# Batch split into five unequal groups, with a new gather pacing table and a re-timed static schedule for the tensor and scalar engines

A Trainium2 kernel in raw Bass, reviewed for correctness before it was run.

## The reference

~~~python
import numpy as np
import jax
import jax.numpy as jnp
def _softmax(x, axis=-1):
    return jax.nn.softmax(x, axis=axis)
def _gelu(x):
    return jax.nn.gelu(x, approximate=True)
def _silu(x):
    return jax.nn.silu(x)
def _sigmoid(x):
    return jax.nn.sigmoid(x)
def _layernorm(x, axis=-1, eps=1e-05):
    m = jnp.mean(x, axis=axis, keepdims=True)
    v = jnp.var(x, axis=axis, keepdims=True)
    return (x - m) / jnp.sqrt(v + eps)
def _scatter_add(tgt, idx, src, axis=0):
    return tgt.at[idx].add(src)
def _segment_sum(src, seg, n):
    return jax.ops.segment_sum(src, seg, n)
kernel_name = 'mk_dlrm_tower_d1_rec_r8_325c94'
def setup_inputs(seed: int=0):
    np.random.seed(seed)
    _w = jnp.asarray
    def _rec_inputs():
        import jax
        import jax.numpy as jnp
        _tk = jax.random.key(seed)
        dense_ctx = jax.random.normal(jax.random.fold_in(_tk, 190), (2048, 16), jnp.float32)
        ids = jnp.stack([jax.random.randint(jax.random.fold_in(_tk, 200 + f), (2048,), 0, v, jnp.int32) for f, v in enumerate([12500, 1250, 1250, 125000, 1250, 12500, 125000, 1000, 1000, 125000, 12500, 1250, 12500, 1250, 1000, 1250, 1250, 1250, 1250, 1250, 1000, 1000, 1250, 1000, 1250, 12500, 12500, 1250, 1250, 12500, 1250, 1000, 1000, 1000, 1000, 1250, 1250, 1000, 1000, 1250])], axis=1)
        tbl_0 = 0.05 * jax.random.normal(jax.random.fold_in(_tk, 500 + 0), (12500, 64), jnp.float32)
        tbl_1 = 0.05 * jax.random.normal(jax.random.fold_in(_tk, 500 + 1), (1250, 64), jnp.float32)
        tbl_2 = 0.05 * jax.random.normal(jax.random.fold_in(_tk, 500 + 2), (1250, 64), jnp.float32)
        tbl_3 = 0.05 * jax.random.normal(jax.random.fold_in(_tk, 500 + 3), (125000, 64), jnp.float32)
        tbl_4 = 0.05 * jax.random.normal(jax.random.fold_in(_tk, 500 + 4), (1250, 64), jnp.float32)
        tbl_5 = 0.05 * jax.random.normal(jax.random.fold_in(_tk, 500 + 5), (12500, 64), jnp.float32)
        tbl_6 = 0.05 * jax.random.normal(jax.random.fold_in(_tk, 500 + 6), (125000, 64), jnp.float32)
        tbl_7 = 0.05 * jax.random.normal(jax.random.fold_in(_tk, 500 + 7), (1000, 64), jnp.float32)
        tbl_8 = 0.05 * jax.random.normal(jax.random.fold_in(_tk, 500 + 8), (1000, 64), jnp.float32)
        tbl_9 = 0.05 * jax.random.normal(jax.random.fold_in(_tk, 500 + 9), (125000, 64), jnp.float32)
        tbl_10 = 0.05 * jax.random.normal(jax.random.fold_in(_tk, 500 + 10), (12500, 64), jnp.float32)
        tbl_11 = 0.05 * jax.random.normal(jax.random.fold_in(_tk, 500 + 11), (1250, 64), jnp.float32)
        tbl_12 = 0.05 * jax.random.normal(jax.random.fold_in(_tk, 500 + 12), (12500, 64), jnp.float32)
        tbl_13 = 0.05 * jax.random.normal(jax.random.fold_in(_tk, 500 + 13), (1250, 64), jnp.float32)
        tbl_14 = 0.05 * jax.random.normal(jax.random.fold_in(_tk, 500 + 14), (1000, 64), jnp.float32)
        tbl_15 = 0.05 * jax.random.normal(jax.random.fold_in(_tk, 500 + 15), (1250, 64), jnp.float32)
        tbl_16 = 0.05 * jax.random.normal(jax.random.fold_in(_tk, 500 + 16), (1250, 64), jnp.float32)
        tbl_17 = 0.05 * jax.random.normal(jax.random.fold_in(_tk, 500 + 17), (1250, 64), jnp.float32)
        tbl_18 = 0.05 * jax.random.normal(jax.random.fold_in(_tk, 500 + 18), (1250, 64), jnp.float32)
        tbl_19 = 0.05 * jax.random.normal(jax.random.fold_in(_tk, 500 + 19), (1250, 64), jnp.float32)
        tbl_20 = 0.05 * jax.random.normal(jax.random.fold_in(_tk, 500 + 20), (1000, 64), jnp.float32)
        tbl_21 = 0.05 * jax.random.normal(jax.random.fold_in(_tk, 500 + 21), (1000, 64), jnp.float32)
        tbl_22 = 0.05 * jax.random.normal(jax.random.fold_in(_tk, 500 + 22), (1250, 64), jnp.float32)
        tbl_23 = 0.05 * jax.random.normal(jax.random.fold_in(_tk, 500 + 23), (1000, 64), jnp.float32)
        tbl_24 = 0.05 * jax.random.normal(jax.random.fold_in(_tk, 500 + 24), (1250, 64), jnp.float32)
        tbl_25 = 0.05 * jax.random.normal(jax.random.fold_in(_tk, 500 + 25), (12500, 64), jnp.float32)
        tbl_26 = 0.05 * jax.random.normal(jax.random.fold_in(_tk, 500 + 26), (12500, 64), jnp.float32)
        tbl_27 = 0.05 * jax.random.normal(jax.random.fold_in(_tk, 500 + 27), (1250, 64), jnp.float32)
        tbl_28 = 0.05 * jax.random.normal(jax.random.fold_in(_tk, 500 + 28), (1250, 64), jnp.float32)
        tbl_29 = 0.05 * jax.random.normal(jax.random.fold_in(_tk, 500 + 29), (12500, 64), jnp.float32)
        tbl_30 = 0.05 * jax.random.normal(jax.random.fold_in(_tk, 500 + 30), (1250, 64), jnp.float32)
        tbl_31 = 0.05 * jax.random.normal(jax.random.fold_in(_tk, 500 + 31), (1000, 64), jnp.float32)
        tbl_32 = 0.05 * jax.random.normal(jax.random.fold_in(_tk, 500 + 32), (1000, 64), jnp.float32)
        tbl_33 = 0.05 * jax.random.normal(jax.random.fold_in(_tk, 500 + 33), (1000, 64), jnp.float32)
        tbl_34 = 0.05 * jax.random.normal(jax.random.fold_in(_tk, 500 + 34), (1000, 64), jnp.float32)
        tbl_35 = 0.05 * jax.random.normal(jax.random.fold_in(_tk, 500 + 35), (1250, 64), jnp.float32)
        tbl_36 = 0.05 * jax.random.normal(jax.random.fold_in(_tk, 500 + 36), (1250, 64), jnp.float32)
        tbl_37 = 0.05 * jax.random.normal(jax.random.fold_in(_tk, 500 + 37), (1000, 64), jnp.float32)
        tbl_38 = 0.05 * jax.random.normal(jax.random.fold_in(_tk, 500 + 38), (1000, 64), jnp.float32)
        tbl_39 = 0.05 * jax.random.normal(jax.random.fold_in(_tk, 500 + 39), (1250, 64), jnp.float32)
        _rk = jax.random.fold_in(_tk, 7)
        W_top1 = 0.0354441 * jax.random.normal(jax.random.fold_in(_tk, 801), (796, 512), jnp.float32)
        W_top2 = 0.0441942 * jax.random.normal(jax.random.fold_in(_tk, 802), (512, 256), jnp.float32)
        W_top3 = 0.0625 * jax.random.normal(jax.random.fold_in(_tk, 803), (256, 1), jnp.float32)
        b_top1 = jnp.zeros((512,), jnp.float32)
        b_top2 = jnp.zeros((256,), jnp.float32)
        return (dense_ctx, ids, tbl_0, tbl_1, tbl_2, tbl_3, tbl_4, tbl_5, tbl_6, tbl_7, tbl_8, tbl_9, tbl_10, tbl_11, tbl_12, tbl_13, tbl_14, tbl_15, tbl_16, tbl_17, tbl_18, tbl_19, tbl_20, tbl_21, tbl_22, tbl_23, tbl_24, tbl_25, tbl_26, tbl_27, tbl_28, tbl_29, tbl_30, tbl_31, tbl_32, tbl_33, tbl_34, tbl_35, tbl_36, tbl_37, tbl_38, tbl_39, W_top1, b_top1, W_top2, b_top2, W_top3)
    dense_ctx, ids, tbl_0, tbl_1, tbl_2, tbl_3, tbl_4, tbl_5, tbl_6, tbl_7, tbl_8, tbl_9, tbl_10, tbl_11, tbl_12, tbl_13, tbl_14, tbl_15, tbl_16, tbl_17, tbl_18, tbl_19, tbl_20, tbl_21, tbl_22, tbl_23, tbl_24, tbl_25, tbl_26, tbl_27, tbl_28, tbl_29, tbl_30, tbl_31, tbl_32, tbl_33, tbl_34, tbl_35, tbl_36, tbl_37, tbl_38, tbl_39, W_top1, b_top1, W_top2, b_top2, W_top3 = _rec_inputs()
    def _L0_rec_setup():
        import jax, jax.numpy as jnp
        import numpy as np
        def _pair_indices(num_fields):
            i_idx, j_idx = np.triu_indices(num_fields, k=1)
            return (jnp.asarray(i_idx), jnp.asarray(j_idx))
        key = jax.random.key(seed)
        k1, k2 = jax.random.split(key)
        B, F, D = (256, 40, 64)
        P = F * (F - 1) // 2
        x = jax.random.normal(k1, (B, F, D), dtype=jnp.float32)
        W = jax.random.normal(k2, (P, D, D), dtype=jnp.float32) * (1.0 / np.sqrt(D))
        return {'x': x, 'W': W}
    _L0_rec_all = _L0_rec_setup()
    _L0_rec_in = {k: v for k, v in _L0_rec_all.items() if k in ('W',)}
    del _L0_rec_all
    return {'dense_ctx': dense_ctx, 'ids': ids, 'tbl_0': tbl_0, 'tbl_1': tbl_1, 'tbl_2': tbl_2, 'tbl_3': tbl_3, 'tbl_4': tbl_4, 'tbl_5': tbl_5, 'tbl_6': tbl_6, 'tbl_7': tbl_7, 'tbl_8': tbl_8, 'tbl_9': tbl_9, 'tbl_10': tbl_10, 'tbl_11': tbl_11, 'tbl_12': tbl_12, 'tbl_13': tbl_13, 'tbl_14': tbl_14, 'tbl_15': tbl_15, 'tbl_16': tbl_16, 'tbl_17': tbl_17, 'tbl_18': tbl_18, 'tbl_19': tbl_19, 'tbl_20': tbl_20, 'tbl_21': tbl_21, 'tbl_22': tbl_22, 'tbl_23': tbl_23, 'tbl_24': tbl_24, 'tbl_25': tbl_25, 'tbl_26': tbl_26, 'tbl_27': tbl_27, 'tbl_28': tbl_28, 'tbl_29': tbl_29, 'tbl_30': tbl_30, 'tbl_31': tbl_31, 'tbl_32': tbl_32, 'tbl_33': tbl_33, 'tbl_34': tbl_34, 'tbl_35': tbl_35, 'tbl_36': tbl_36, 'tbl_37': tbl_37, 'tbl_38': tbl_38, 'tbl_39': tbl_39, 'W_top1': W_top1, 'b_top1': b_top1, 'W_top2': W_top2, 'b_top2': b_top2, 'W_top3': W_top3, 'L0_rec_W': _L0_rec_in['W']}
def reference(dense_ctx, ids, tbl_0, tbl_1, tbl_2, tbl_3, tbl_4, tbl_5, tbl_6, tbl_7, tbl_8, tbl_9, tbl_10, tbl_11, tbl_12, tbl_13, tbl_14, tbl_15, tbl_16, tbl_17, tbl_18, tbl_19, tbl_20, tbl_21, tbl_22, tbl_23, tbl_24, tbl_25, tbl_26, tbl_27, tbl_28, tbl_29, tbl_30, tbl_31, tbl_32, tbl_33, tbl_34, tbl_35, tbl_36, tbl_37, tbl_38, tbl_39, W_top1, b_top1, W_top2, b_top2, W_top3, L0_rec_W):
    import jax
    import jax.numpy as jnp
    def _L0_rec_ref(x, W):
        import jax, jax.numpy as jnp
        import numpy as np
        def _pair_indices(num_fields):
            i_idx, j_idx = np.triu_indices(num_fields, k=1)
            return (jnp.asarray(i_idx), jnp.asarray(j_idx))
        B, F, D = x.shape
        i_idx, j_idx = _pair_indices(F)
        vi = x[:, i_idx, :]
        vj = x[:, j_idx, :]
        viW = jnp.einsum('bpd,pde->bpe', vi, W)
        out = jnp.einsum('bpe,bpe->bp', viW, vj)
        return out
    e = jnp.stack([tbl_0[ids[:, 0]], tbl_1[ids[:, 1]], tbl_2[ids[:, 2]], tbl_3[ids[:, 3]], tbl_4[ids[:, 4]], tbl_5[ids[:, 5]], tbl_6[ids[:, 6]], tbl_7[ids[:, 7]], tbl_8[ids[:, 8]], tbl_9[ids[:, 9]], tbl_10[ids[:, 10]], tbl_11[ids[:, 11]], tbl_12[ids[:, 12]], tbl_13[ids[:, 13]], tbl_14[ids[:, 14]], tbl_15[ids[:, 15]], tbl_16[ids[:, 16]], tbl_17[ids[:, 17]], tbl_18[ids[:, 18]], tbl_19[ids[:, 19]], tbl_20[ids[:, 20]], tbl_21[ids[:, 21]], tbl_22[ids[:, 22]], tbl_23[ids[:, 23]], tbl_24[ids[:, 24]], tbl_25[ids[:, 25]], tbl_26[ids[:, 26]], tbl_27[ids[:, 27]], tbl_28[ids[:, 28]], tbl_29[ids[:, 29]], tbl_30[ids[:, 30]], tbl_31[ids[:, 31]], tbl_32[ids[:, 32]], tbl_33[ids[:, 33]], tbl_34[ids[:, 34]], tbl_35[ids[:, 35]], tbl_36[ids[:, 36]], tbl_37[ids[:, 37]], tbl_38[ids[:, 38]], tbl_39[ids[:, 39]]], axis=1)
    z = _L0_rec_ref(e, L0_rec_W)
    z = z.reshape(z.shape[0], -1)
    h = jnp.concatenate([z, dense_ctx], axis=1)
    h = jnp.maximum(h @ W_top1 + b_top1, 0.0)
    h = jnp.maximum(h @ W_top2 + b_top2, 0.0)
    y = h @ W_top3
    return y
_drawn_inputs = setup_inputs
def setup_inputs(seed=0):
    import zlib
    import numpy as np
    out = dict(_drawn_inputs(seed))
    spreads = {'b_top1': (0.0, 0.1), 'b_top2': (0.0, 0.1)}
    factors = {}
    for name, (base, spread) in spreads.items():
        noise = np.random.default_rng([zlib.crc32(name.encode()), seed]).standard_normal(out[name].shape)
        drawn = base * np.exp(spread * noise) if base else spread * noise
        out[name] = jnp.asarray(drawn.astype(out[name].dtype))
    for name, factor in factors.items():
        out[name] = (out[name] * factor).astype(out[name].dtype)
    return out
~~~

## The kernel before

This version passed the check below.

~~~python
import concourse.bass as bass
import concourse.mybir as mybir
import numpy as np
from contextlib import ExitStack
B, F, D, DENSE = 2048, 40, 64, 16
N1, N2 = 512, 256
P128 = 128
GROUPS = 4
GB = B // GROUPS
TILES = GB // P128
PAIRS = F // 2
def unit_list():
    out = []
    for k in reversed(range(PAIRS)):
        out += [(k, jp) for jp in range(PAIRS - 1, k, -1)]
        if k % 2 == 0:
            out.append((k, k))
    return out
UNITS = unit_list()
NU = len(UNITS)
QUADS = NU // 2
ZT = 7
FIRST_QUADS = QUADS - 32 * (ZT // 2)
DENSE_ROW = 16
W_COLS = 2 * D
W_UNITS, W_SLOTS = 10, 3
W_LOADS = NU // W_UNITS
START = {}
for _n, (_k, _jp) in enumerate(UNITS):
    START.setdefault(_k, _n)
START[PAIRS - 1] = 0
def z_part(q):
    return (0, q) if q < FIRST_QUADS else (1 + (q - FIRST_QUADS) // 32, (q - FIRST_QUADS) % 32)
def part_end(p):
    return FIRST_QUADS + 32 * p
def z_place(block, half):
    part, at = z_part(block // 4)
    if part == 0:
        return 32 * (block % 4) + 2 * at + half, 0
    return 32 * (block % 4) + at, 2 * part - 1 + half
def unit_pairs(n):
    k, jp = UNITS[n]
    if k == jp:
        return [(0, 1, 2 * k, 2 * k + 1, False), (1, 0, 2 * k + 2, 2 * k + 3, True)]
    return [(b, h, 2 * k + b, 2 * jp + h, False) for b in range(2) for h in range(2)]
def z_slot(g, t):
    return ZT if t == 0 and g % 2 else t
U_SLOTS, P_SLOTS, STAGE_SLOTS = 3, 12, 6
BATCH = 4
PACE = 6.4
RAMP_UNITS, UNITS_PER_PAIR, PAIR_LEAD = 112, 10, 18
MLP_STEPS = N1 // P128 + N2 // P128 + 1
TOTAL = GROUPS * NU
def tr_at(m):
    g, r = divmod(m, PAIRS)
    if g == 0:
        first = START[PAIRS - 1 - r]
        return first - 0.5 + 0.01 * r if r < 9 else min(first - 4.5, PACE * m - 16)
    return RAMP_UNITS + UNITS_PER_PAIR * (m - PAIRS) + PAIR_LEAD + 0.3
def gather_after(m, i):
    if m < PAIRS:
        return 0
    return RAMP_UNITS + UNITS_PER_PAIR * (m - PAIRS) + i * UNITS_PER_PAIR // (2 * TILES)
def red_at(q):
    batch = 2 * q // BATCH
    return min((batch + 2) * BATCH - 0.5 + 0.0001 * (q % BATCH), TOTAL - 0.4 + 0.0001 * q)
def mlp_at(g, m):
    at = red_at((g + 1) * QUADS - 1)
    if g == GROUPS - 1:
        return at + 0.01 * (m + 1)
    return at + (m + 1) * BATCH + 0.1 + (BATCH if m >= 4 else 0) + (BATCH if m == 6 else 0)
def pe_order():
    steps = [(tr_at(m), ("tr", *divmod(m, PAIRS))) for m in range(GROUPS * PAIRS)]
    steps += [(n, ("main", *divmod(n, NU))) for n in range(TOTAL)]
    steps += [(red_at(q), ("red", *divmod(q, QUADS))) for q in range(GROUPS * QUADS)]
    steps += [(mlp_at(g, m), ("mlp", g, m)) for g in range(GROUPS) for m in range(MLP_STEPS)]
    return [s for _, s in sorted(steps, key=lambda x: x[0])]
PE_STEPS = pe_order()
U_USES = [s for s in PE_STEPS if s[0] != "red"]
U_AT = {s: k for k, s in enumerate(U_USES)}
ZP = 1 + ZT // 2
def act_order():
    steps = [(tr_at(m) + 0.001, ("v", *divmod(m, PAIRS))) for m in range(GROUPS * PAIRS)]
    steps += [(red_at(g * QUADS + part_end(p) - 1) + 0.001, ("z", g, p)) for g in range(GROUPS) for p in range(ZP)]
    steps += [(mlp_at(g, m) + 0.001, ("mlp", g, m)) for g in range(GROUPS) for m in range(MLP_STEPS)]
    return [s for _, s in sorted(steps, key=lambda x: x[0])]
def build(nc, ids, tables, dense_t, w_units, w1, b1, w2, b2, w3, y):
    fp32, i32 = mybir.dt.float32, mybir.dt.int32
    ALU = mybir.AluOpType
    ACT = mybir.ActivationFunctionType
    ctx = ExitStack()
    with ctx:
        def sb(name, shape, dt=fp32):
            return ctx.enter_context(nc.sbuf_tensor(name, shape, dt))
        def sem(name):
            return ctx.enter_context(nc.semaphore(name))
        V = sb("V", [P128, 2, PAIRS, GB])
        wf = sb("wf", [P128, W_SLOTS, W_UNITS * W_COLS])
        P = sb("P", [P128, P_SLOTS, 2, GB])
        z = sb("z", [P128, ZT + 1, GB])
        w1s = sb("w1s", [P128, ZT, N1])
        w2s = sb("w2s", [P128, N1 // P128, N2])
        w3s = sb("w3s", [P128, N2 // P128])
        b1s = sb("b1s", [P128, N1 // P128])
        b2s = sb("b2s", [P128, N2 // P128])
        h1 = sb("h1", [P128, N1 // P128, GB])
        h2 = sb("h2", [P128, N2 // P128, GB])
        ys = sb("ys", [P128, GB])
        stage = sb("stage", [P128, STAGE_SLOTS, TILES, P128])
        idx = sb("idx", [P128, GROUPS * TILES, F], i32)
        ident = sb("ident", [P128, P128])
        sel = sb("sel", [P128, 62])
        half = sb("half", [P128, 63])
        Ups = ctx.enter_context(nc.psum_tensor("Ups", [P128, U_SLOTS, 2, GB], fp32))
        Zps = ctx.enter_context(nc.psum_tensor("Zps", [P128, 2, GB], fp32))
        idx_loaded = sem("idx_loaded")
        consts_loaded = sem("consts_loaded")
        ident_zeroed = sem("ident_zeroed")
        ident_ready = sem("ident_ready")
        sel_zeroed = sem("sel_zeroed")
        sel_ready = sem("sel_ready")
        gathered = [sem(f"gathered{n}") for n in range(STAGE_SLOTS)]
        wf_loaded = [sem(f"wf_loaded{n}") for n in range(W_SLOTS)]
        dense_loaded = sem("dense_loaded")
        tr_done = sem("tr_done")
        main_done = sem("main_done")
        red_done = sem("red_done")
        mlp_done = sem("mlp_done")
        mul_done = sem("mul_done")
        v_done = sem("v_done")
        z_done = sem("z_done")
        mlp_out = sem("mlp_out")
        y_written = sem("y_written")
        block = ctx.enter_context(nc.Block())
        def wait(eng, s, value):
            if value > 0:
                eng.wait_ge(s, value)
        @block.sync
        def _(sp):
            sp.dma_start(idx[:, :, :], ids).then_inc(idx_loaded, 16)
            for c in range(GROUPS * W_LOADS):
                if c == W_SLOTS:
                    for dst, src in (
                        (w1s[:, :, :], w1),
                        (w2s[:, :, :], w2.rearrange("(k p) n -> p k n", p=P128)),
                        (w3s[:, :], w3),
                        (b1s[:, :], b1),
                        (b2s[:, :], b2),
                    ):
                        sp.dma_start(dst, src).then_inc(consts_loaded, 16)
                wait(sp, main_done, (c - W_SLOTS + 1) * W_UNITS)
                x = c % W_LOADS
                sp.dma_start(wf[:, c % W_SLOTS, :], w_units[:, x * W_UNITS * W_COLS:(x + 1) * W_UNITS * W_COLS]
                             ).then_inc(wf_loaded[c % W_SLOTS], 16)
            sp.wait_ge(y_written, 16 * GROUPS)
        @block.gpsimd
        def _(pool):
            pool.memset(ident[:, :], 0.0).then_inc(ident_zeroed, 1)
            pool.wait_ge(ident_zeroed, 1)
            pool.affine_select(out=ident[:, :], in_=ident[:, :], compare_op=ALU.not_equal, fill=1.0, base=0,
                               pattern=[[-1, P128]], channel_multiplier=1).then_inc(ident_ready, 1)
            pool.wait_ge(idx_loaded, 16)
            for m in range(GROUPS * PAIRS):
                g, r = divmod(m, PAIRS)
                wait(pool, tr_done, m - STAGE_SLOTS + 1)
                for t in range(TILES):
                    for f in range(2):
                        wait(pool, mul_done, gather_after(m, 2 * t + f))
                        field = 2 * (PAIRS - 1 - r) + f
                        pool.indirect_dma_start(
                            out=stage[:, m % STAGE_SLOTS, t, D * f:D * f + D], out_offset=None, in_=tables[field][:, :],
                            in_offset=bass.IndirectOffsetOnAxis(ap=idx[:, g * TILES + t, field:field + 1], axis=0),
                        ).then_inc(gathered[m % STAGE_SLOTS], 16)
        @block.scalar
        def _(act):
            for kind, g, x in act_order():
                if kind == "v":
                    m = g * PAIRS + x
                    slot = U_AT[("tr", g, x)] % U_SLOTS
                    act.wait_ge(tr_done, m + 1)
                    wait(act, mul_done, (g - 1) * NU)
                    act.copy(V[:, g % 2, PAIRS - 1 - x, :], Ups[:, slot, 0, :]).then_inc(v_done, 1)
                elif kind == "z":
                    act.wait_ge(red_done, g * QUADS + part_end(x))
                    if g and x:
                        act.wait_ge(mlp_done, (g - 1) * MLP_STEPS + 4)
                    if g > 1 and not x:
                        act.wait_ge(mlp_done, (g - 2) * MLP_STEPS + 4)
                    if x:
                        act.copy(z[:, 2 * x - 1:2 * x + 1, :], Zps[:, :, :]).then_inc(z_done, 1)
                    else:
                        act.copy(z[:, z_slot(g, 0), :], Zps[:, 0, :]).then_inc(z_done, 1)
                        act.wait_ge(z_done, g * ZP + 1)
                        act.dma_start(z[DENSE_ROW:DENSE_ROW + DENSE, z_slot(g, 0), :],
                                      dense_t[:, g * GB:(g + 1) * GB]).then_inc(dense_loaded, 16)
                else:
                    slot = U_AT[("mlp", g, x)] % U_SLOTS
                    if g == 0 and x == 0:
                        act.wait_ge(consts_loaded, 16 * 5)
                    act.wait_ge(mlp_done, g * MLP_STEPS + x + 1)
                    if x < 4:
                        act.activation(h1[:, x, :], Ups[:, slot, 0, :], ACT.Relu, bias=b1s[:, x:x + 1]
                                       ).then_inc(mlp_out, 1)
                    elif x < 6:
                        act.activation(h2[:, x - 4, :], Ups[:, slot, 0, :], ACT.Relu, bias=b2s[:, x - 4:x - 3]
                                       ).then_inc(mlp_out, 1)
                    else:
                        wait(act, y_written, 16 * g)
                        act.copy(ys[0:1, :], Ups[0:1, slot, 0, :]).then_inc(mlp_out, 1)
                        act.wait_ge(mlp_out, (g + 1) * MLP_STEPS)
                        act.dma_start(y[g * GB:(g + 1) * GB, :].rearrange("n o -> o n"), ys[0:1, :]
                                      ).then_inc(y_written, 16)
        @block.vector
        def _(dve):
            dve.memset(sel[:, :], 0.0).then_inc(sel_zeroed, 1)
            dve.wait_ge(sel_zeroed, 1)
            dve.memset(sel[0:D, 30:31], 1.0).then_inc(sel_ready, 1)
            dve.memset(sel[D:P128, 31:32], 1.0).then_inc(sel_ready, 1)
            dve.memset(half[:, :], 0.0).then_inc(sel_zeroed, 1)
            dve.wait_ge(sel_zeroed, 2)
            dve.memset(half[:, 31:32], 1.0).then_inc(sel_ready, 1)
            for n in range(TOTAL):
                g, x = divmod(n, NU)
                k, jp = UNITS[x]
                slot = U_AT[("main", g, x)] % U_SLOTS
                if k == jp:
                    v = V[:, g % 2, k:k + 2, :]
                else:
                    v = V[:, g % 2, jp:jp + 1, :].to_broadcast([P128, 2, GB])
                dve.wait_ge(main_done, n + 1)
                wait(dve, red_done, (n - P_SLOTS) // 2 + 1)
                dve.tensor_tensor(P[:, n % P_SLOTS, :, :], Ups[:, slot, :, :], v, ALU.mult).then_inc(mul_done, 1)
        @block.tensor
        def _(pe):
            pe.wait_ge(ident_ready, 1)
            pe.wait_ge(sel_ready, 3)
            def wait_slot(step):
                k = U_AT[step] - U_SLOTS
                if k < 0:
                    return
                kind, g, x = U_USES[k]
                if kind == "main":
                    pe.wait_ge(mul_done, g * NU + x + 1)
                elif kind == "tr":
                    pe.wait_ge(v_done, g * PAIRS + x + 1)
                else:
                    pe.wait_ge(mlp_out, g * MLP_STEPS + x + 1)
            for step in PE_STEPS:
                kind, g, x = step
                if kind != "red":
                    wait_slot(step)
                    slot = U_AT[step] % U_SLOTS
                if kind == "tr":
                    m = g * PAIRS + x
                    pe.wait_ge(gathered[m % STAGE_SLOTS], 16 * 2 * TILES * (m // STAGE_SLOTS + 1))
                    for t in range(TILES):
                        last = pe.transpose(Ups[:, slot, 0, P128 * t:P128 * (t + 1)], stage[:, m % STAGE_SLOTS, t, :],
                                            ident[:, :])
                    last.then_inc(tr_done, 1)
                elif kind == "main":
                    n = g * NU + x
                    k, jp = UNITS[x]
                    c, u = divmod(n, W_UNITS)
                    if u == 0:
                        pe.wait_ge(wf_loaded[c % W_SLOTS], 16 * (c // W_SLOTS + 1))
                    pe.wait_ge(v_done, g * PAIRS + PAIRS - k)
                    for strip in range(4):
                        for b in range(2):
                            rows, out = slice(D * b, D * b + D), slice(32 * strip, 32 * strip + 32)
                            pair = k + 1 if b and k == jp else k
                            at = u * W_COLS + 32 * strip
                            last = pe.matmul(Ups[out, slot, b, :], wf[rows, c % W_SLOTS, at:at + 32],
                                             V[rows, g % 2, pair, :], start=True, stop=True)
                    last.then_inc(main_done, 1)
                elif kind == "red":
                    part, at = z_part(x)
                    pe.wait_ge(mul_done, g * NU + 2 * x + 2)
                    if at == 0:
                        wait(pe, z_done, g * ZP + part)
                    for strip in range(4):
                        n = g * NU + 2 * x + strip // 2
                        out = slice(32 * strip, 32 * strip + 32)
                        start, stop = at == 0, x + 1 == part_end(part)
                        if part == 0:
                            last = pe.matmul(Zps[out, 0, :], sel[:, 30 - 2 * at:62 - 2 * at],
                                             P[:, n % P_SLOTS, strip % 2, :], start=start, stop=stop)
                            continue
                        for h in range(2):
                            rows = slice(D * h, D * h + D)
                            last = pe.matmul(Zps[out, h, :], half[rows, 31 - at:63 - at],
                                             P[rows, n % P_SLOTS, strip % 2, :], start=start, stop=stop)
                    last.then_inc(red_done, 1)
                elif x < 4:
                    if x == 0:
                        pe.wait_ge(consts_loaded, 16 * 5)
                        pe.wait_ge(dense_loaded, 16 * (g + 1))
                    for k in range(ZT):
                        if x == 0 and k in (0, ZT - 2):
                            pe.wait_ge(z_done, g * ZP + (ZP if k else ZP - 1))
                        last = pe.matmul(Ups[:, slot, 0, :], w1s[:, k, P128 * x:P128 * (x + 1)], z[:, z_slot(g, k), :],
                                         start=k == 0, stop=k == ZT - 1)
                    last.then_inc(mlp_done, 1)
                elif x < 6:
                    for k in range(4):
                        if x == 4:
                            pe.wait_ge(mlp_out, g * MLP_STEPS + k + 1)
                        last = pe.matmul(Ups[:, slot, 0, :], w2s[:, k, P128 * (x - 4):P128 * (x - 3)], h1[:, k, :],
                                         start=k == 0, stop=k == 3)
                    last.then_inc(mlp_done, 1)
                else:
                    for k in range(2):
                        pe.wait_ge(mlp_out, g * MLP_STEPS + 5 + k)
                        last = pe.matmul(Ups[0:1, slot, 0, :], w3s[:, k:k + 1], h2[:, k, :], start=k == 0, stop=k == 1)
                    last.then_inc(mlp_done, 1)
def kernel(**inputs):
    import concourse.bacc as bacc
    from concourse.bass_utils import run_bass_kernel_spmd
    W = np.asarray(inputs["L0_rec_W"])
    W1 = np.asarray(inputs["W_top1"])
    first = {}
    for i in range(F):
        first[i] = sum(F - 1 - a for a in range(i))
    wu = np.zeros((2, D, NU, 2, D), W.dtype)
    w1 = np.zeros((P128, ZT, N1), W1.dtype)
    for n in range(NU):
        for block, half, i, j, turned in unit_pairs(n):
            pair = first[i] + j - i - 1
            wu[block, :, n, half, :] = W[pair].T if turned else W[pair]
            row, tile = z_place(2 * n + block, half)
            w1[row, tile] = W1[pair]
    pairs = F * (F - 1) // 2
    w1[DENSE_ROW:DENSE_ROW + DENSE, 0] = W1[pairs:]
    arrays = {
        "ids": np.ascontiguousarray(np.asarray(inputs["ids"]).reshape(B // P128, P128, F).transpose(1, 0, 2)),
        "dense_t": np.ascontiguousarray(np.asarray(inputs["dense_ctx"]).T),
        "w_units": wu.reshape(P128, NU * W_COLS),
        "w1": w1,
        "b1": np.ascontiguousarray(np.asarray(inputs["b_top1"]).reshape(-1, P128).T),
        "w2": np.ascontiguousarray(inputs["W_top2"]),
        "b2": np.ascontiguousarray(np.asarray(inputs["b_top2"]).reshape(-1, P128).T),
        "w3": np.ascontiguousarray(np.asarray(inputs["W_top3"]).reshape(-1, P128).T),
    }
    for f in range(F):
        arrays[f"tbl_{f}"] = np.ascontiguousarray(inputs[f"tbl_{f}"])
    nc = bacc.Bacc("TRN2", target_bir_lowering=False, num_devices=1)
    t = {k: nc.dram_tensor(k, a.shape, mybir.dt.from_np(a.dtype), kind="ExternalInput").ap()
         for k, a in arrays.items()}
    y = nc.dram_tensor("y", [B, 1], mybir.dt.float32, kind="ExternalOutput").ap()
    build(nc, t["ids"], [t[f"tbl_{f}"] for f in range(F)], t["dense_t"], t["w_units"], t["w1"], t["b1"],
          t["w2"], t["b2"], t["w3"], y)
    r = run_bass_kernel_spmd(nc, [arrays], core_ids=[0])
    return r.results[0]["y"]
~~~

## The change

The batch of 2048 rows was processed as four equal groups of 512. It is now cut into groups of 256, 384, 512, 512 and 384 rows, so that the first group's gathers finish sooner and the tail is shorter. Buffers keep the size of the largest group, and each operand is sliced to its group's rows. A piecewise-linear table paces the gathers against finished multiplies, staging drops to five slots, and transposes, reductions and MLP steps are placed at batch boundaries in one static order.

~~~diff
--- before.py
+++ after.py
@@ -4,11 +4,12 @@
 from contextlib import ExitStack
 B, F, D, DENSE = 2048, 40, 64, 16
 N1, N2 = 512, 256
 P128 = 128
-GROUPS = 4
-GB = B // GROUPS
-TILES = GB // P128
+SIZES = (256, 384, 512, 512, 384)
+GROUPS = len(SIZES)
+GB = max(SIZES)
+FIRST_ROW = [sum(SIZES[:_g]) for _g in range(GROUPS)]
 PAIRS = F // 2
 def unit_list():
     out = []
     for k in reversed(range(PAIRS)):
@@ -20,8 +21,9 @@
 NU = len(UNITS)
 QUADS = NU // 2
 ZT = 7
 FIRST_QUADS = QUADS - 32 * (ZT // 2)
+ZP = 1 + ZT // 2
 DENSE_ROW = 16
 W_COLS = 2 * D
 W_UNITS, W_SLOTS = 10, 3
 W_LOADS = NU // W_UNITS
@@ -44,32 +46,38 @@
         return [(0, 1, 2 * k, 2 * k + 1, False), (1, 0, 2 * k + 2, 2 * k + 3, True)]
     return [(b, h, 2 * k + b, 2 * jp + h, False) for b in range(2) for h in range(2)]
 def z_slot(g, t):
     return ZT if t == 0 and g % 2 else t
-U_SLOTS, P_SLOTS, STAGE_SLOTS = 3, 12, 6
-BATCH = 4
-PACE = 6.4
-RAMP_UNITS, UNITS_PER_PAIR, PAIR_LEAD = 112, 10, 18
+U_SLOTS, P_SLOTS, STAGE_SLOTS = 3, 12, 5
+BATCH, LAG = 4, 4
 MLP_STEPS = N1 // P128 + N2 // P128 + 1
 TOTAL = GROUPS * NU
+LAND_UNITS = 4
+def gathers(m):
+    return 2 * SIZES[m // PAIRS] // P128
+def gathered_count(m):
+    return sum(gathers(x) for x in range(m % STAGE_SLOTS, m + 1, STAGE_SLOTS))
+PACE = ((2 * PAIRS * SIZES[0] // P128, 134), (113, 200), (200, 322), (256, 400), (360, 530), (PAIRS * B // 64, 880))
+def gather_after(m, i):
+    at = sum(gathers(x) for x in range(m)) + i
+    for (g0, u0), (g1, u1) in zip(PACE, PACE[1:]):
+        if g0 <= at < g1:
+            return u0 + (at - g0) * (u1 - u0) // (g1 - g0)
+    return 0
+def boundary(n):
+    return n + (BATCH - 1 - n) % BATCH + 0.5
 def tr_at(m):
     g, r = divmod(m, PAIRS)
+    first = g * NU + START[PAIRS - 1 - r]
     if g == 0:
-        first = START[PAIRS - 1 - r]
-        return first - 0.5 + 0.01 * r if r < 9 else min(first - 4.5, PACE * m - 16)
-    return RAMP_UNITS + UNITS_PER_PAIR * (m - PAIRS) + PAIR_LEAD + 0.3
-def gather_after(m, i):
-    if m < PAIRS:
-        return 0
-    return RAMP_UNITS + UNITS_PER_PAIR * (m - PAIRS) + i * UNITS_PER_PAIR // (2 * TILES)
+        return first - 0.5 + 0.01 * r if r < 14 else min(first - 4.5, 102 + 8.5 * (r - 14))
+    return min(boundary(gather_after(m, gathers(m) - 1) + LAND_UNITS), first - 1.5) + 0.0001 * r
 def red_at(q):
-    batch = 2 * q // BATCH
-    return min((batch + 2) * BATCH - 0.5 + 0.0001 * (q % BATCH), TOTAL - 0.4 + 0.0001 * q)
+    last = 2 * q + 1
+    return min(boundary(last + LAG), TOTAL - 0.4) + 0.01 + 0.00001 * q
 def mlp_at(g, m):
     at = red_at((g + 1) * QUADS - 1)
-    if g == GROUPS - 1:
-        return at + 0.01 * (m + 1)
-    return at + (m + 1) * BATCH + 0.1 + (BATCH if m >= 4 else 0) + (BATCH if m == 6 else 0)
+    return at + 0.01 * (m + 1) if g == GROUPS - 1 else int(at) + (m + (m >= 4) + (m == 6)) * BATCH + 0.6
 def pe_order():
     steps = [(tr_at(m), ("tr", *divmod(m, PAIRS))) for m in range(GROUPS * PAIRS)]
     steps += [(n, ("main", *divmod(n, NU))) for n in range(TOTAL)]
     steps += [(red_at(q), ("red", *divmod(q, QUADS))) for q in range(GROUPS * QUADS)]
@@ -77,13 +85,12 @@
     return [s for _, s in sorted(steps, key=lambda x: x[0])]
 PE_STEPS = pe_order()
 U_USES = [s for s in PE_STEPS if s[0] != "red"]
 U_AT = {s: k for k, s in enumerate(U_USES)}
-ZP = 1 + ZT // 2
 def act_order():
-    steps = [(tr_at(m) + 0.001, ("v", *divmod(m, PAIRS))) for m in range(GROUPS * PAIRS)]
-    steps += [(red_at(g * QUADS + part_end(p) - 1) + 0.001, ("z", g, p)) for g in range(GROUPS) for p in range(ZP)]
-    steps += [(mlp_at(g, m) + 0.001, ("mlp", g, m)) for g in range(GROUPS) for m in range(MLP_STEPS)]
+    steps = [(tr_at(m) + 0.000001, ("v", *divmod(m, PAIRS))) for m in range(GROUPS * PAIRS)]
+    steps += [(red_at(g * QUADS + part_end(p) - 1) + 0.000001, ("z", g, p)) for g in range(GROUPS) for p in range(ZP)]
+    steps += [(mlp_at(g, m) + 0.000001, ("mlp", g, m)) for g in range(GROUPS) for m in range(MLP_STEPS)]
     return [s for _, s in sorted(steps, key=lambda x: x[0])]
 def build(nc, ids, tables, dense_t, w_units, w1, b1, w2, b2, w3, y):
     fp32, i32 = mybir.dt.float32, mybir.dt.int32
     ALU = mybir.AluOpType
@@ -105,10 +112,10 @@
         b2s = sb("b2s", [P128, N2 // P128])
         h1 = sb("h1", [P128, N1 // P128, GB])
         h2 = sb("h2", [P128, N2 // P128, GB])
         ys = sb("ys", [P128, GB])
-        stage = sb("stage", [P128, STAGE_SLOTS, TILES, P128])
-        idx = sb("idx", [P128, GROUPS * TILES, F], i32)
+        stage = sb("stage", [P128, STAGE_SLOTS, GB // P128, P128])
+        idx = sb("idx", [P128, B // P128, F], i32)
         ident = sb("ident", [P128, P128])
         sel = sb("sel", [P128, 62])
         half = sb("half", [P128, 63])
         Ups = ctx.enter_context(nc.psum_tensor("Ups", [P128, U_SLOTS, 2, GB], fp32))
@@ -162,54 +169,58 @@
             pool.wait_ge(idx_loaded, 16)
             for m in range(GROUPS * PAIRS):
                 g, r = divmod(m, PAIRS)
                 wait(pool, tr_done, m - STAGE_SLOTS + 1)
-                for t in range(TILES):
+                if 0 < m < PAIRS:
+                    pool.wait_ge(gathered[(m - 1) % STAGE_SLOTS], 16 * gathered_count(m - 1))
+                for t in range(SIZES[g] // P128):
                     for f in range(2):
                         wait(pool, mul_done, gather_after(m, 2 * t + f))
                         field = 2 * (PAIRS - 1 - r) + f
                         pool.indirect_dma_start(
                             out=stage[:, m % STAGE_SLOTS, t, D * f:D * f + D], out_offset=None, in_=tables[field][:, :],
-                            in_offset=bass.IndirectOffsetOnAxis(ap=idx[:, g * TILES + t, field:field + 1], axis=0),
+                            in_offset=bass.IndirectOffsetOnAxis(ap=idx[:, FIRST_ROW[g] // P128 + t, field:field + 1], axis=0),
                         ).then_inc(gathered[m % STAGE_SLOTS], 16)
         @block.scalar
         def _(act):
             for kind, g, x in act_order():
+                rows = SIZES[g]
                 if kind == "v":
                     m = g * PAIRS + x
                     slot = U_AT[("tr", g, x)] % U_SLOTS
                     act.wait_ge(tr_done, m + 1)
                     wait(act, mul_done, (g - 1) * NU)
-                    act.copy(V[:, g % 2, PAIRS - 1 - x, :], Ups[:, slot, 0, :]).then_inc(v_done, 1)
+                    act.copy(V[:, g % 2, PAIRS - 1 - x, :rows], Ups[:, slot, 0, :rows]).then_inc(v_done, 1)
                 elif kind == "z":
                     act.wait_ge(red_done, g * QUADS + part_end(x))
                     if g and x:
                         act.wait_ge(mlp_done, (g - 1) * MLP_STEPS + 4)
                     if g > 1 and not x:
                         act.wait_ge(mlp_done, (g - 2) * MLP_STEPS + 4)
                     if x:
-                        act.copy(z[:, 2 * x - 1:2 * x + 1, :], Zps[:, :, :]).then_inc(z_done, 1)
+                        act.copy(z[:, 2 * x - 1:2 * x + 1, :rows], Zps[:, :, :rows]).then_inc(z_done, 1)
                     else:
-                        act.copy(z[:, z_slot(g, 0), :], Zps[:, 0, :]).then_inc(z_done, 1)
+                        act.copy(z[:, z_slot(g, 0), :rows], Zps[:, 0, :rows]).then_inc(z_done, 1)
                         act.wait_ge(z_done, g * ZP + 1)
-                        act.dma_start(z[DENSE_ROW:DENSE_ROW + DENSE, z_slot(g, 0), :],
-                                      dense_t[:, g * GB:(g + 1) * GB]).then_inc(dense_loaded, 16)
+                        act.dma_start(z[DENSE_ROW:DENSE_ROW + DENSE, z_slot(g, 0), :rows],
+                                      dense_t[:, FIRST_ROW[g]:FIRST_ROW[g] + rows]).then_inc(dense_loaded, 16)
                 else:
                     slot = U_AT[("mlp", g, x)] % U_SLOTS
+                    out = Ups[:, slot, 0, :rows]
                     if g == 0 and x == 0:
                         act.wait_ge(consts_loaded, 16 * 5)
                     act.wait_ge(mlp_done, g * MLP_STEPS + x + 1)
                     if x < 4:
-                        act.activation(h1[:, x, :], Ups[:, slot, 0, :], ACT.Relu, bias=b1s[:, x:x + 1]
+                        act.activation(h1[:, x, :rows], out, ACT.Relu, bias=b1s[:, x:x + 1]
                                        ).then_inc(mlp_out, 1)
                     elif x < 6:
-                        act.activation(h2[:, x - 4, :], Ups[:, slot, 0, :], ACT.Relu, bias=b2s[:, x - 4:x - 3]
+                        act.activation(h2[:, x - 4, :rows], out, ACT.Relu, bias=b2s[:, x - 4:x - 3]
                                        ).then_inc(mlp_out, 1)
                     else:
                         wait(act, y_written, 16 * g)
-                        act.copy(ys[0:1, :], Ups[0:1, slot, 0, :]).then_inc(mlp_out, 1)
+                        act.copy(ys[0:1, :rows], out[0:1, :]).then_inc(mlp_out, 1)
                         act.wait_ge(mlp_out, (g + 1) * MLP_STEPS)
-                        act.dma_start(y[g * GB:(g + 1) * GB, :].rearrange("n o -> o n"), ys[0:1, :]
+                        act.dma_start(y[FIRST_ROW[g]:FIRST_ROW[g] + rows, :].rearrange("n o -> o n"), ys[0:1, :rows]
                                       ).then_inc(y_written, 16)
         @block.vector
         def _(dve):
             dve.memset(sel[:, :], 0.0).then_inc(sel_zeroed, 1)
@@ -221,40 +232,42 @@
             dve.memset(half[:, 31:32], 1.0).then_inc(sel_ready, 1)
             for n in range(TOTAL):
                 g, x = divmod(n, NU)
                 k, jp = UNITS[x]
-                slot = U_AT[("main", g, x)] % U_SLOTS
+                rows = SIZES[g]
                 if k == jp:
-                    v = V[:, g % 2, k:k + 2, :]
+                    v = V[:, g % 2, k:k + 2, :rows]
                 else:
-                    v = V[:, g % 2, jp:jp + 1, :].to_broadcast([P128, 2, GB])
+                    v = V[:, g % 2, jp:jp + 1, :rows].to_broadcast([P128, 2, rows])
                 dve.wait_ge(main_done, n + 1)
                 wait(dve, red_done, (n - P_SLOTS) // 2 + 1)
-                dve.tensor_tensor(P[:, n % P_SLOTS, :, :], Ups[:, slot, :, :], v, ALU.mult).then_inc(mul_done, 1)
+                dve.tensor_tensor(P[:, n % P_SLOTS, :, :rows], Ups[:, U_AT[("main", g, x)] % U_SLOTS, :, :rows], v, ALU.mult
+                                  ).then_inc(mul_done, 1)
         @block.tensor
         def _(pe):
             pe.wait_ge(ident_ready, 1)
             pe.wait_ge(sel_ready, 3)
             def wait_slot(step):
-                k = U_AT[step] - U_SLOTS
-                if k < 0:
+                at = U_AT[step] - U_SLOTS
+                if at < 0:
                     return
-                kind, g, x = U_USES[k]
+                kind, g, x = U_USES[at]
                 if kind == "main":
                     pe.wait_ge(mul_done, g * NU + x + 1)
                 elif kind == "tr":
                     pe.wait_ge(v_done, g * PAIRS + x + 1)
                 else:
                     pe.wait_ge(mlp_out, g * MLP_STEPS + x + 1)
             for step in PE_STEPS:
                 kind, g, x = step
+                size = SIZES[g]
                 if kind != "red":
                     wait_slot(step)
                     slot = U_AT[step] % U_SLOTS
                 if kind == "tr":
                     m = g * PAIRS + x
-                    pe.wait_ge(gathered[m % STAGE_SLOTS], 16 * 2 * TILES * (m // STAGE_SLOTS + 1))
-                    for t in range(TILES):
+                    pe.wait_ge(gathered[m % STAGE_SLOTS], 16 * gathered_count(m))
+                    for t in range(size // P128):
                         last = pe.transpose(Ups[:, slot, 0, P128 * t:P128 * (t + 1)], stage[:, m % STAGE_SLOTS, t, :],
                                             ident[:, :])
                     last.then_inc(tr_done, 1)
                 elif kind == "main":
@@ -268,10 +281,10 @@
                         for b in range(2):
                             rows, out = slice(D * b, D * b + D), slice(32 * strip, 32 * strip + 32)
                             pair = k + 1 if b and k == jp else k
                             at = u * W_COLS + 32 * strip
-                            last = pe.matmul(Ups[out, slot, b, :], wf[rows, c % W_SLOTS, at:at + 32],
-                                             V[rows, g % 2, pair, :], start=True, stop=True)
+                            last = pe.matmul(Ups[out, slot, b, :size], wf[rows, c % W_SLOTS, at:at + 32],
+                                             V[rows, g % 2, pair, :size], start=True, stop=True)
                     last.then_inc(main_done, 1)
                 elif kind == "red":
                     part, at = z_part(x)
                     pe.wait_ge(mul_done, g * NU + 2 * x + 2)
@@ -281,37 +294,37 @@
                         n = g * NU + 2 * x + strip // 2
                         out = slice(32 * strip, 32 * strip + 32)
                         start, stop = at == 0, x + 1 == part_end(part)
                         if part == 0:
-                            last = pe.matmul(Zps[out, 0, :], sel[:, 30 - 2 * at:62 - 2 * at],
-                                             P[:, n % P_SLOTS, strip % 2, :], start=start, stop=stop)
+                            last = pe.matmul(Zps[out, 0, :size], sel[:, 30 - 2 * at:62 - 2 * at],
+                                             P[:, n % P_SLOTS, strip % 2, :size], start=start, stop=stop)
                             continue
                         for h in range(2):
                             rows = slice(D * h, D * h + D)
-                            last = pe.matmul(Zps[out, h, :], half[rows, 31 - at:63 - at],
-                                             P[rows, n % P_SLOTS, strip % 2, :], start=start, stop=stop)
+                            last = pe.matmul(Zps[out, h, :size], half[rows, 31 - at:63 - at],
+                                             P[rows, n % P_SLOTS, strip % 2, :size], start=start, stop=stop)
                     last.then_inc(red_done, 1)
                 elif x < 4:
                     if x == 0:
                         pe.wait_ge(consts_loaded, 16 * 5)
                         pe.wait_ge(dense_loaded, 16 * (g + 1))
                     for k in range(ZT):
                         if x == 0 and k in (0, ZT - 2):
                             pe.wait_ge(z_done, g * ZP + (ZP if k else ZP - 1))
-                        last = pe.matmul(Ups[:, slot, 0, :], w1s[:, k, P128 * x:P128 * (x + 1)], z[:, z_slot(g, k), :],
+                        last = pe.matmul(Ups[:, slot, 0, :size], w1s[:, k, P128 * x:P128 * (x + 1)], z[:, z_slot(g, k), :size],
                                          start=k == 0, stop=k == ZT - 1)
                     last.then_inc(mlp_done, 1)
                 elif x < 6:
                     for k in range(4):
                         if x == 4:
                             pe.wait_ge(mlp_out, g * MLP_STEPS + k + 1)
-                        last = pe.matmul(Ups[:, slot, 0, :], w2s[:, k, P128 * (x - 4):P128 * (x - 3)], h1[:, k, :],
+                        last = pe.matmul(Ups[:, slot, 0, :size], w2s[:, k, P128 * (x - 4):P128 * (x - 3)], h1[:, k, :size],
                                          start=k == 0, stop=k == 3)
                     last.then_inc(mlp_done, 1)
                 else:
                     for k in range(2):
                         pe.wait_ge(mlp_out, g * MLP_STEPS + 5 + k)
-                        last = pe.matmul(Ups[0:1, slot, 0, :], w3s[:, k:k + 1], h2[:, k, :], start=k == 0, stop=k == 1)
+                        last = pe.matmul(Ups[0:1, slot, 0, :size], w3s[:, k:k + 1], h2[:, k, :size], start=k == 0, stop=k == 1)
                     last.then_inc(mlp_done, 1)
 def kernel(**inputs):
     import concourse.bacc as bacc
     from concourse.bass_utils import run_bass_kernel_spmd
~~~

## The check

The check is the build for the chip, then a run in the instruction-level simulator with its race detector on. The run must end, and the outputs must be finite and agree with the reference within bounds. The ways it can end:

A. it passes
B. a data race: two accesses to the same memory (SBUF, PSUM or DRAM) that nothing orders, a PSUM bank conflict among them
C. a semaphore race: a wait that different increments can meet, or an increment or clear that is not ordered with a wait and can change what the wait sees
D. deadlock or hang: instructions wait on each other for ever, whether the build finds the cycle, the simulator stops, or the run times out
E. NaN or inf turns up in an output or on the way
F. wrong values: finite, but they differ from the reference by more than the check allows
G. a read of memory that was never written or still holds another tile's data, or an access out of bounds
H. the build refuses the kernel: no space, an operand or instruction that the hardware rules do not allow, or a check of the builder such as low-precision accumulation
I. the chip stops the program with an error

## The review, before the run

**Space.** `V` takes 81,920 bytes per partition, `P` 49,152, `z` 16,384 and `stage` now 10,240. With the rest the total is about 209,400 of roughly 212,990 usable. It was about 211,500 before, so it fits. `Ups` takes six PSUM banks and `Zps` two, unchanged.

**Indices.** `SIZES` sums to 2048. `FIRST_ROW` is 0, 256, 640, 1152, 1664, all multiples of 128. The `idx`, `dense_t` and `y` slices therefore tile the batch exactly. Every use of `V`, `P`, `z`, `h1`, `h2`, `ys`, `Ups` and `Zps` is cut to the same group's rows for writer and reader, so no stale columns are read. Quads never straddle groups, because `NU` = 200 is even.

**Gather semaphores.** Gathers per pair are 4, 6, 8, 8, 6, and 20 × 32 = 640 matches the end of `PACE`. `gathered_count(m)` sums exactly the pairs that used the slot, for example 4·4 + 6 = 22 at m = 22. Slot reuse waits on `tr_done` ≥ m−4, which is transpose m−5. So no increment of the next trip can meet an earlier wait, including the new ramp wait on `gathered[(m - 1) % STAGE_SLOTS]`. The largest count is 2048, against 1792 before.

**Deadlock: the least trusted place.** A transpose sits at `min(boundary(G + 4), first - 1.5)`, where G is its last `gather_after`. If the second term wins, G must still be reachable from mains placed earlier.
- In group 1 the second term wins for r = 7 to 11. Positions are 222.5, 230.5, 238.5, 248.5, 258.5, against G = 219, 228, 236, 244, 253. Each holds.
- In groups 2 to 4 the boundary term wins throughout. The tightest are r = 9 and r = 11 in groups 2 and 3, for example 435.5 against 438.5.
- Positions rise strictly with m across group edges: 144.5→151.5, 327.5→335.5, 535.5→543.5, 735.5→743.5. (Group 2's last G of 528 gives 535.5.) So `tr_done` and `v_done` count in order.
- In group 0, each transpose precedes its first main: the last are 93.5, 107.5, 119, 127.5, 136, 144.5 against 98, 112, 128, 144, 162, 180.

The scalar queue uses the same keys plus 1e-6, below every spacing used (1e-4 for transposes, 1e-5 for reductions). Its order therefore follows the tensor order.

**P slots.** Multiply n waits for quad (n−12)//2. That reduction sits no later than n−4.5 in the tensor order, so it never waits on a later main. The final `TOTAL - 0.4` clamp keeps quads 496 to 499 in order.

**V reuse.** `wait(act, mul_done, (g - 1) * NU)` covers group g−2's multiplies. Each multiply waits on `main_done`, so tensor reads of `V` are covered too. The required 200, 400 and 600 come before positions 335, 543 and 743.

**Zps and z.** Each part ends on an odd quad, the last of its boundary, so its copy precedes the next part's `start`. That `start` waits on `z_done`. Tile 0 alternates slots through `z_slot`; tiles 1 to 6 wait on `mlp_done` of the previous group. MLP step 3 lies at 200(g+1)+15.6 and the next part 1 copy near +75.5. Group g+1's dense load is issued after a reduction at +11.5, later than the `dense_loaded` wait at +3.6.

**U slots.** Every use waits for release of the use three earlier, through `mul_done`, `v_done` or `mlp_out`, each monotone. Two engines never hold one bank.

**Weights.** There are 100 loads, c = n // 10 stays aligned because 200 = 20 · 10, and slot reuse is guarded by `main_done`.

**Builder.** `TILES`, `RAMP_UNITS`, `UNITS_PER_PAIR` and `PAIR_LEAD` are gone from all uses. `out[0:1, :]` slices an access pattern again, as the kernel already does for DRAM ones. Matmul widths are 256, 384 or 512, within one bank.

**Numerics.** The arithmetic stays fp32, with the same per-row sums.

Chances: A 91%, B 2%, C 1%, D 2%, E 0.5%, F 1%, G 1%, H 1%, I 0.5%.

Forecast: A

## The result

The version passed the check. It also gave the right result on a Trainium2 chip.

## Which parts matter

Each of these was run through the same check:

- the change without its part at lines 290 to 313 (from `last = pe.matmul(Zps[out, h, :], half[rows, 31 - at:63 - at],`) of the kernel before: read memory that it had not written, or went out of bounds ("RuntimeError: Attempt to read data for sbuf tensor P (id: 8) accessed memory that's partially uninitialized")

## Why

The run passed in the simulator and the result was right on the chip, so the ordering below is a reading of why. One run with a part left out decides one point.

**Matching widths (decided by a run).** Buffers stay 512 columns wide, but group 0 has 256 rows. The multiply writes only `P[:, n % P_SLOTS, :, :rows]`. Every later reader must therefore be cut to the same width, as in `P[rows, n % P_SLOTS, strip % 2, :size]`.

With lines 290 to 313 of the old kernel kept, the run stopped: "RuntimeError: Attempt to read data for sbuf tensor P (id: 8) accessed memory that's partially uninitialized". Those lines hold the reductions of parts 1 to 3 and all MLP matmuls. The error names `P`, so it settles the reduction. The `z`, `h1` and `h2` reads in the same lines were not isolated.

**Gather counts.** Pairs now have 4, 6, 8, 8 or 6 gathers, so a slot's total is no longer a multiple of one constant. `gathered_count(m)` sums exactly the pairs that used the slot, and the tensor engine waits for 16 times that. Had the wait kept a constant 8 per trip, the first transpose would wait for 128 while pair 0 delivers 64. More increments on that slot come only with pair 5, which waits for `tr_done` from that transpose, so the engines would hang (not run).

**Stage reuse.** `wait(pool, tr_done, m - STAGE_SLOTS + 1)` requires transpose m−5 to be done before pair m's gathers overwrite its slot. It uses the new slot count of 5 by name.

**Static order against pacing.** A gather waits for `mul_done` to reach `gather_after(m, i)`; its transpose sits at a fixed place in the tensor queue. In group 1, r = 8, the last gather needs 228 multiplies and the transpose is at 230.5, so mains up to 230 come first.

If the table had asked for 232, main 231 would stand behind the transpose in code order. The transpose would wait for the gather, the gather for multiply 231, and that multiply for main 231, for ever (not run). `first - 1.5` in `tr_at` keeps transposes ahead of the mains that use them; the table's values keep the gathers early enough.

**`P` reuse.** `LAG` is 4, so quad 0 lies just above 7.5 while multiply 12, the first to reuse its `P` slot, needs main 12. A lag large enough to put that reduction behind the `Ups` use that takes over main 12's slot would close a cycle through `wait(dve, red_done, (n - P_SLOTS) // 2 + 1)` (not run).

**`V` reuse.** Group g writes the half that group g−2 used; `wait(act, mul_done, (g - 1) * NU)` covers those multiplies, and each multiply follows its mains.

**`Zps` and `z`.** A part's first matmul waits with `wait(pe, z_done, g * ZP + part)`, after the copy of the previous part. Tile 0 alternates by `z_slot`; the other tiles wait on `mlp_done` of the previous group.

**Not settled.** No run varies the pacing table, `LAG`, the five stage slots or the ramp wait on the previous pair's gathers. Nothing shown says whether the version is faster.

## On a chip

Several gathers share one semaphore, and the Trainium skill's page "DMA: Bandwidth & Descriptors" says only the full count tells that all the bytes have landed. The code waits for the full sum of all gathers issued so far on the slot, and the chip run gave the right result. How the pacing table fits the chip's gather times is not shown.

## The review in hindsight

The review was right. The place it trusted least was the comparison of each late transpose with its last gather threshold, such as 230.5 against 228 in group 1. That is where a static order and a runtime pacing can contradict each other, and the numbers hold on recount.

Its line "Every use of `V`, `P`, `z`, `h1`, `h2`, `ys`, `Ups` and `Zps` is cut to the same group's rows for writer and reader" is the point the left-out run bears out for `P`. It was stated without quoting a pair of lines; setting the multiply's `:rows` beside the reduction's `:size` would have shown it.

One detail can be added to its line that the `TOTAL - 0.4` clamp keeps quads 496 to 499 in order. Before the small added terms, quads 496 and 497 fall at 999.5 by themselves, and only 498 and 499 are clamped to 999.6. The order claimed is correct.

## What to carry to other kernels

When equal groups become unequal but buffers keep the largest size, pair every producer's slice with each consumer's slice: one reader left at full width reads columns the small group never wrote. Where the increments per trip now differ, replace a semaphore target that multiplied a constant by a trip count with a sum over the trips that really used that slot. Where one engine's order is fixed at build time and another is paced by a counter, check for each item that the counter value it needs comes from work placed earlier in the fixed order.
